# A change to a kernel

A Trainium2 kernel in raw Bass. Each change is traced through the code before it is run; then its result is given, and at the end why.

## The inputs

From the reference program:

~~~python
kernel_name = 'mk_recurrent_d1_jaxref_r8_9f6400'
~~~

The reference program's inputs, by name, type and shape:

~~~text
L0_attn_x: float32 [8, 256, 256]
L0_attn_w_dq: float32 [192, 256]
L0_attn_w_uq: float32 [256, 192]
L0_attn_w_dkv: float32 [64, 256]
L0_attn_w_uk: float32 [256, 64]
L0_attn_w_uv: float32 [256, 64]
L0_attn_w_qr: float32 [1024, 192]
L0_attn_w_kr: float32 [1024, 256]
L0_attn_w_out: float32 [256, 256]
L0_ffn_Wq: float32 [256, 256]
L0_ffn_Wk: float32 [256, 256]
L0_ffn_Wv: float32 [256, 256]
L0_ffn_Wo: float32 [256, 256]
L0_ffn_w_ln1: float32 [256]
L0_ffn_w_ln2: float32 [256]
L0_ffn_Wr: float32 [8, 256]
L0_ffn_Wg: float32 [8, 512, 256]
L0_ffn_Wu: float32 [8, 512, 256]
L0_ffn_Wd: float32 [8, 256, 512]
~~~

## The kernel

This version passes the check below. Parts that the changes do not touch are left out, as marked.

~~~python
from contextlib import ExitStack
import numpy as np
import concourse.bass as bass
from concourse import mybir
F32 = mybir.dt.float32
F32R = mybir.dt.float32r
BF16 = mybir.dt.bfloat16
U32 = mybir.dt.uint32
ALU = mybir.AluOpType
ACT = mybir.ActivationFunctionType
AX = mybir.AxisListType
P = 128
B, S, E = 8, 256, 256
H, D, RD = 16, 16, 64
CQ, CKV = 192, 64
NE, FF = 8, 512
T = B * S
TT = T // P
ET = E // P
HW = RD + D
MROW = HW
G = 4
NG = H // G
PADV = 32
ST = 64
MROW2 = 3 * D
V1 = D
QC, KC, VC = 0, H * HW, 2 * H * HW
Q2C = VC + H * D
V2C = Q2C + 2 * H * D
WC = V2C + H * D
# ... lines 32 to 37 stand in the diff
WG, WU, WD = 0, ET * FF, 2 * ET * FF
WE = WD + IT * E
def wait(engine, semaphore, value):
# ... lines 41 to 47 stand in the diff
            return stack.enter_context(nc.sbuf_tensor(name, shape, dt))
        def sem(name):
            return ctx.enter_context(nc.semaphore(name))
        xn = sb("xn", [P, TT, E])
        s_dram = nc.dram_tensor("mla_branch", (T, E), F32).ap()
        s_view = s_dram.rearrange("(t p) e -> p t e", p=P)
        idf = sb("idf", [P, P])
# ... lines 55 to 62 left out
        early = ExitStack()
        late = ExitStack()
        cos_t = sb("cos_t", [P, ET, HW], F32, early)
        sin_t = sb("sin_t", [P, ET, RD], F32, early)
        wh = sb("wh", [P, ET, WC], F32R, early)
        wl = sb("wl", [P, ET, WC], F32R, early)
        ln1 = sb("ln1", [P, ET], F32, early)
        xb = sb("xb", [P, 2, E], F32, early)
        rb = sb("rb", [P, 2], F32, early)
        xth = sb("xth", [P, ET, S], F32R, early)
        xtl = sb("xtl", [P, ET, S], F32R, early)
        tok = sb("tok", [P, 4, G, P], F32, early)
# ... lines 75 to 86 stand in the diff
        w_uqr_raw = sb("w_uqr_raw", [P, 2, H * HW], F32, prep)
        w_dq_raw = sb("w_dq_raw", [P, 2, E], F32, prep)
        w_dkv_raw = sb("w_dkv_raw", [CKV, E], F32, prep)
        w_ukv_raw = sb("w_ukv_raw", [CKV, 2 * H * D], F32, prep)
# ... lines 91 to 96 stand in the diff
        wo2 = sb("wo2", [P, ET, E], F32, late)
        qt2 = sb("qt2", [P, H, S], F32R, late)
        kt2 = sb("kt2", [P, H // 2, S], F32R, late)
        v2 = sb("v2", [P, 2, H, PADV], F32, late)
        ex = sb("ex", [P, 2 * G, 3 * P], F32, late)
        ov = sb("ov", [P, NG, S], F32, late)
        rec = sb("rec", [P, 2, H], F32, late)
        otk = sb("otk", [P, 2, H, D], F32, late)
# ... lines 105 to 111 stand in the diff
        raw = sb("raw", [P, 2, WE], F32, moe)
        weh = sb("weh", [P, 2, WE], F32R, moe)
        wel = sb("wel", [P, 2, WE], F32R, moe)
        x2h = sb("x2h", [P, ET, T], F32R, moe)
        x2l = sb("x2l", [P, ET, T], F32R, moe)
# ... lines 117 to 134 left out
        ps = [ctx.enter_context(nc.psum_tensor(f"ps{i}", [P, 512], F32)) for i in range(8)]
# ... lines 136 to 138 left out
        s_k = sem("constants_loaded")
        s_x = [sem("x_first_half_loaded"), sem("x_second_half_loaded")]
        cast = sem("masks_cast")
        clear = sem("pads_set")
# ... lines 143 to 159 left out
        roped = sem("rope_products")
# ... lines 161 to 168 left out
        mtr1 = sem("mla_max_transposed")
        mte1 = sem("mla_max_kept")
# ... lines 171 to 176 stand in the diff
        rc1 = sem("mla_reciprocal")
        on1 = sem("mla_heads_normalised")
        fb1 = sem("mla_heads_back")
        of1 = sem("mla_heads_back_kept")
        o1 = sem("mla_out")
# ... lines 182 to 188 stand in the diff
        tr2 = sem("mha_transposed")
        t2e = sem("mha_qk_kept")
        t2o = sem("mha_q_odd_kept")
        m2d = sem("mha_scores")
        mx2 = sem("mha_max")
        mtr2 = sem("mha_max_transposed")
        mte2 = sem("mha_max_kept")
        md2 = sem("mha_max_row")
        st2 = sem("mha_scores_t")
        ex2 = sem("mha_exp")
        pv2 = sem("mha_pv")
        ov2 = sem("mha_heads_kept")
# ... lines 201 to 206 left out
        x2d = sem("ffn_residual")
# ... lines 208 to 237 left out
        fin = sem("result_ready")
        s_out = sem("stored")
# ... lines 240 to 251 stand in the diff
        @block.sync
        def _(sp):
            for dst, src in ((w_dq_raw[0:P, 0, :], w_dq[0:P, :]), (w_dq_raw[0:CQ - P, 1, :], w_dq[P:CQ, :]),
                             (w_uqr_raw[0:P, 0, :], w_uqr[0:P, :]), (w_uqr_raw[0:CQ - P, 1, :], w_uqr[P:CQ, :]),
                             (w_dkv_raw[:, :], w_dkv), (w_ukv_raw[:, :], w_ukv)):
                sp.dma_start(dst, src).then_inc(s_lr, 16)
            for dst, src in ((w_cols_raw[:, :, :], w_cols.rearrange("(m p) n -> p m n", p=P)),
                             (ln1[:, :], w_ln1)):
                sp.dma_start(dst, src).then_inc(s_w, 16)
            for dst, src in ((ln2[:, :], w_ln2),
                             (wr[:, :, :], w_r.rearrange("(m p) n -> p m n", p=P)),
                             (wo1[:, :, :], w_out.rearrange("(m p) e -> p m e", p=P)),
                             (wo2[:, :, :], w_o.rearrange("(m p) e -> p m e", p=P))):
# ... lines 265 to 277 stand in the diff
            with sp.Fori(0, last) as b:
                row1(b)
# ... lines 280 to 283 left out
            def load(e, s):
                sp.dma_start(raw[:, s, :], w_experts[e, :, :]).then_inc(rawd[s], 16)
            sp.wait_ge(pv1, NG * B)
            load(0, 0)
            sp.dma_start(iot[:, :, :], experts_iota).then_inc(iotd, 16)
            load(1, 1)
            store_s(last)
            sp.wait_ge(x2d, B)
            sp.wait_ge(sst, 16 * B)
            sp.dma_start(xr[:, :, :], x.rearrange("(t p) e -> p t e", p=P)).then_inc(xrd, 16)
            sp.dma_start(s_tok[:, :, :], s_view).then_inc(xrd, 16)
            with sp.Fori(0, NE // 2 - 1) as i:
                for s in range(2):
                    sp.wait_ge(weld, 2 * i + s + 1)
                    sp.dma_start(raw[:, s, :],
# ... lines 299 to 301 left out
            for j in range(TT // 4):
                sp.wait_ge(fin, j + 1)
                sp.dma_start(o_v[:, 4 * j:4 * j + 4, :], xr[:, 4 * j:4 * j + 4, :]).then_inc(s_out, 16)
            sp.wait_ge(s_out, 16 * (TT // 4))
        @block.gpsimd
        def _(pool):
            nc.gpsimd.memset(mhalf[:, :], -0.5)
# ... lines 309 to 331 stand in the diff
        def order(step_proj, step_tr, after):
            for i in range(2 * 9 + 2):
# ... lines 334 to 339 left out
        def _(pe):
            def mm(o, a, m, start, stop, **k):
                return nc.tensor.matmul(o, a, m, start=start, stop=stop, skip_group_check=True, **k)
            pe.wait_ge(s_lr, 16 * 6)
            w = 0
            for m in range(ET):
                cols = slice(m * P, (m + 1) * P)
                for c in range(NG + 1):
                    if w >= 8:
                        pe.wait_ge(combl, w - 7)
                    if c < NG:
                        o = ps[w % 8][:, 0:CH]
                        mm(o, w_dq_raw[:, 0, cols], w_uqr_raw[:, 0, c * CH:(c + 1) * CH], True, False)
                        i = mm(o, w_dq_raw[0:CQ - P, 1, cols], w_uqr_raw[0:CQ - P, 1, c * CH:(c + 1) * CH],
# ... lines 354 to 366 left out
            def max_t(b, negm, mx, mtr):
                wait(pe, mx, 16 * b + H)
                for t in range(2):
                    i = nc.tensor.transpose(ps[2][0:H, t * P:(t + 1) * P], negm[:, t, :], idf[:, :])
                i.then_inc(mtr, 1)
            def project_heads(b, ov_, fa, on_, fb, of_, wo, od):
                def to_tokens():
                    wait(pe, ov_, NG * b + NG)
                    for tt in range(2):
                        for g in range(NG):
                            i = nc.tensor.transpose(ps[6 + tt][:, g * P:(g + 1) * P],
                                                    ov[:, g, tt * P:(tt + 1) * P], idf[:, :])
                    i.then_inc(fa, 1)
                def back():
                    wait(pe, on_, b + 1)
                    for e in range(ET):
                        for tt in range(2):
                            a = otk[:, tt, :, :].rearrange("p h c -> p (h c)")[:, e * P:(e + 1) * P]
                            i = nc.tensor.transpose(ps[6][:, (2 * e + tt) * P:(2 * e + tt + 1) * P], a, idf[:, :])
                    i.then_inc(fb, 1)
                def project():
                    wait(pe, of_, b + 1)
                    for tt in range(2):
                        for e in range(ET):
                            i = mm(ps[7][:, tt * E:(tt + 1) * E], otf[:, e, tt * P:(tt + 1) * P], wo[:, e, :],
# ... lines 392 to 394 left out
            def close1(b):
                return project_heads(b, ov1, fa1, on1, fb1, of1, wo1, o1)
# ... lines 397 to 403 stand in the diff
                        i = nc.tensor.transpose(ps[0][:, (2 * e + tt) * P:(2 * e + tt + 1) * P],
                                                xb[:, tt, e * P:(e + 1) * P], idf[:, :])
                i.then_inc(tr0, 1)
            def stage_p1(b, after):
                wait(pe, v2d, b)
                wait(pe, xtld, b + 1)
                def step_proj(i):
                    tt, c = i // 9, i % 9
                    if i >= 2:
# ... lines 413 to 415 left out
                        else:
                            wait(pe, roped, 16 * b + 8 * (j // 9) + j % 9 + 1)
# ... lines 418 to 420 left out
                    else:
                        proj(ps[i % 2][:, 0:H * D], VC, H * D, tt).then_inc(p1d, 1)
                def step_tr(i, n):
                    wait(pe, tokd, 16 * b + n + 1)
                    if n == 0:
                        wait(pe, mte2, b)
                    if n >= 2:
                        wait(pe, qke, 16 * b + n - 1)
                    for j in range(G):
                        t = nc.tensor.transpose(ps[2 + n % 2][:, j * P:(j + 1) * P], tok[:, n % 4, j, :],
                                                idf[:, :])
                    t.then_inc(tr1, 1)
                order(step_proj, step_tr, after)
            def project_qk2(b, tt):
# ... lines 435 to 441 stand in the diff
                proj(ps[1][:, 0:H * D], V2C, H * D, 0)
                proj(ps[1][:, H * D:2 * H * D], V2C, H * D, 1).then_inc(p2d, 1)
            def stage_p2(b, after):
                max_t(b, negm1, mx1, mtr1)
# ... lines 446 to 461 stand in the diff
                for t in range(2):
                    mm(o[:, t * S:(t + 1) * S], q[:, t * P:(t + 1) * P], k, True, False)
                    i = mm(o[:, 3 * P * t:3 * P * t + P], idb[:, :], maskb[:, 0, :], False, True)
# ... lines 465 to 477 left out
            def max2(b):
                def head(h):
                    if h == 0:
                        wait(pe, t2e, 8 * b + 8)
                        wait(pe, t2o, 4 * b + 4)
                    if h >= 2:
# ... lines 484 to 493 stand in the diff
                        wait(pe, ov_, NG * b + g - 1)
                    for k, (o0, e0, n) in enumerate(((0, P, S), (P, 0, P))):
                        for j in range(G):
                            h = G * g + j
                            i = mm(ps[6 + g % 2][PADV * j:PADV * (j + 1), o0:o0 + n], v[:, k, h, :],
                                   ex[:, h % (2 * G), e0:e0 + n], k == 0, k == 1, tile_position=(0, PADV * j))
                    i.then_inc(pv, 1)
                for h in range(H):
                    if h >= 2:
                        wait(pe, ex_, 16 * b + h - 1)
                    scores_t(h, ps[4 + h % 2]).then_inc(st, 1)
                    max_head(h)
                    if h >= G and h % G == G - 1:
                        values(h // G - 1)
# ... lines 508 to 517 stand in the diff
                mm(o[:, 2 * P:4 * P], kt2[:, h // 2, 0:P], qt2[:, h, :], True, False)
                return mm(o[:, 2 * P:3 * P], idb[:, :], maskb[:, 1, :], False, True)
            def stage_t1(b, after):
                def before_h0():
# ... lines 522 to 542 stand in the diff
                    to_tokens, back, project = close2(b - 1)
                    after2 = {0: to_tokens, 5: back}
# ... lines 545 to 549 left out
                if more:
                    to_tokens, back, project = close1(b)
                    stage_p1(b + 1, {0: lambda: max_t(b, negm2, mx2, mtr2), 1: to_tokens, 4: back, 7: project,
                                     17: lambda: project_qk2(b + 1, 0)})
                    stage_t2(b, max1(b + 1), next_mha(b + 1))
                else:
                    max_t(b, negm2, mx2, mtr2)
                    closing = dict(zip((0, 3, 5), close1(b)))
# ... lines 558 to 565 left out
                return ps[t % 4] if t < EARLY else ps[6 + t % 2]
            def route_transpose(t):
# ... lines 568 to 574 stand in the diff
                for e in range(ET):
                    i = nc.tensor.transpose(route_bank(t)[:, e * P:(e + 1) * P], xb2[:, t % 2, e * P:(e + 1) * P],
                                            idf[:, :])
                i.then_inc(tr3, 1)
            def route_logits(t):
                wait(pe, ytd, t + 1)
                for e in range(ET):
                    i = mm(route_bank(t)[:, E:E + NE], yt[:, t % 2, e, :], wr[:, e, :], e == 0, e == ET - 1)
                i.then_inc(lgd, 1)
            transpose_x(0)
            stage_p1(0, {17: lambda: project_qk2(0, 0)})
# ... lines 586 to 589 left out
            with pe.Fori(1, last) as b:
# ... lines 591 to 615 left out
            def expert(e, s, first, final):
# ... lines 617 to 632 left out
                with pe.Fori(1 if first else 0, NC - 1) as c:
# ... lines 634 to 642 left out
            with pe.Fori(1, NE // 2 - 1) as i:
# ... lines 644 to 648 left out
        def _(act):
            def copy(o, a):
                return nc.scalar.activation(o, a, ACT.Copy)
            for j in range(2):
# ... lines 653 to 659 stand in the diff
                for c in range(NG + 1):
                    w = (NG + 1) * m + c
                    act.wait_ge(comb, w + 1)
                    o = ps[w % 8]
                    if c < NG:
                        copy(wh[:, m, QC + c * CH:QC + (c + 1) * CH], o[:, 0:CH]).then_inc(combh, 1)
                    else:
                        copy(wh[:, m, KC:VC].rearrange("p (h c) -> p h c", h=H)[:, :, RD:HW],
                             o[:, 0:H * D].rearrange("p (h c) -> p h c", h=H))
                        copy(wh[:, m, VC:VC + H * D], o[:, H * D:2 * H * D]).then_inc(combh, 1)
            products_high(0)
            act.wait_ge(s_w, 16 * 2)
            for m in range(ET):
                copy(rope_part(wh, m), w_cols_raw[:, m, 0:H * RD].rearrange("p (h c) -> p h c", h=H)).then_inc(wfh, 1)
            products_high(1)
# ... lines 675 to 687 stand in the diff
            def rounded(b, g):
                wait(act, qke, 16 * b + 10 + 2 * (g // 2))
                wait(act, m1d, 16 * b + 2 * max(g - 1, 0))
                copy(kr[:, g % 2, :, :], kt[:, 2 * g:2 * g + 2, :]).then_inc(rkd, 1)
            def x_high(b):
                wait(act, tr0, b + 1)
                wait(act, p2d, 3 * b)
# ... lines 695 to 701 stand in the diff
                    if i % 9 == 8:
                        wait(act, p1d, 18 * b + i + 1)
                        copy(v1[:, i // 9, :, 0:D],
                             ps[i % 2][:, 0:H * D].rearrange("p (h c) -> p h c", h=H)).then_inc(v1d, 1)
                def step_tr(i, n):
                    wait(act, tr1, 16 * b + n + 1)
                    g, tt = n % 8 // 2, n // 8
# ... lines 709 to 720 stand in the diff
                for tt in range(2):
                    i = nc.scalar.activation(v2[:, tt, :, 0:D],
                                             ps[1][:, tt * H * D:(tt + 1) * H * D].rearrange("p (h c) -> p h c", h=H),
# ... lines 724 to 740 stand in the diff
                def keep(g):
                    if g == 0:
                        fa_before()
                    wait(act, pv, NG * b + g + 1)
                    copy(ov[:, g, :], ps[6 + g % 2][:, 0:S]).then_inc(ov_, 1)
                for h in range(H):
                    g = h // G
                    wait(act, st, 16 * b + h + 1)
                    if h % G == 0 and g >= 2:
                        wait(act, pv, NG * b + g - 1)
                    nc.scalar.activation(ex[:, h % (2 * G), :], ps[4 + h % 2][:, P:4 * P], ACT.Exp,
                                         scale=scale).then_inc(ex_, 1)
                    if h in (9, 13):
                        keep((h - 9) // G)
# ... lines 755 to 757 left out
            act.wait_ge(clear, 2)
            def batch(b, first, more):
# ... lines 760 to 763 left out
                exps(b, st1, ex1, pv1, ov1, lambda: wait(act, pv2, NG * b), lambda: wait(act, fa2, b),
                     float(HW) ** -0.5, after)
# ... lines 766 to 776 stand in the diff
                        keep_back(b, fb1, of1, o1)
                    after[3] = scaled3
                exps(b, st2, ex2, pv2, ov2, lambda: wait(act, pv1, NG * b + NG), lambda: wait(act, fa1, b + 1),
                     float(D) ** -0.5, after)
                if not more:
                    keep_back(b, fb2, of2, o2)
            def scaled(t):
# ... lines 784 to 787 left out
                for e in range(ET):
                    a = nc.scalar.activation(yt[:, t % 2, e, :], o[:, e * P:(e + 1) * P], ACT.Copy,
                                             scale=ln2[:, e:e + 1])
                a.then_inc(ytd, 1)
# ... lines 792 to 801 stand in the diff
            batch(last, False, False)
# ... lines 803 to 817 left out
            with act.Fori(2, NE * NC) as n:
# ... lines 819 to 824 left out
        def _(dve):
            def copy(o, a):
                return nc.vector.tensor_copy(o, a)
            def minus(o, a, b):
                return nc.vector.tensor_tensor(o, a, b.bitcast(F32), ALU.subtract)
# ... lines 830 to 841 left out
            def products_low(m):
                for c in range(NG + 1):
# ... lines 844 to 846 left out
                    if c < NG:
                        cs = slice(QC + c * CH, QC + (c + 1) * CH)
                        minus(wl[:, m, cs], o[:, 0:CH], wh[:, m, cs]).then_inc(combl, 1)
                    else:
# ... lines 851 to 853 left out
                        minus(wl[:, m, cs], o[:, H * D:2 * H * D], wh[:, m, cs]).then_inc(combl, 1)
            products_low(0)
            dve.wait_ge(powd, 1)
            nc.vector.tensor_tensor(msq[:, :], mv[:, :, 1], rstd[:, :], ALU.mult).then_inc(msd, 1)
            dve.wait_ge(msd, 1)
            nc.vector.tensor_tensor(msq[:, :], msq[:, :], rstd[:, :], ALU.mult).then_inc(msd, 1)
# ... lines 860 to 868 left out
            def mha_weights_low():
                for m in range(ET):
                    dve.wait_ge(wfh, ET + m + 1)
                    nc.vector.scalar_tensor_tensor(out=wl[:, m, Q2C:WC], in0=w_cols_raw[:, m, H * RD:],
                                                   scalar=ln1[:, m:m + 1], in1=wh[:, m, Q2C:WC].bitcast(F32),
                                                   op0=ALU.mult, op1=ALU.subtract).then_inc(wdone, 1)
            def copy_batch(b):
                wait(dve, tr0, b)
                copy(xb[:, :, :], xn[:, bass.ds(2 * b, 2), :]).then_inc(xbd, 1)
            def copy_rms1(b):
                wait(dve, v2d, b)
                copy(rb[:, :], rms1[:, bass.ds(2 * b, 2)]).then_inc(rbd, 1)
# ... lines 881 to 897 left out
            def keep_s(b):
                wait(dve, sst, 16 * b)
                copy(s_b[:, :, :].rearrange("p t e -> p (t e)"), ps[7][:, :]).then_inc(sd, 1)
            def keep_x2(b):
                a = xn[:, bass.ds(2 * b, 2), :]
                nc.vector.tensor_tensor(a, ps[7][:, :].rearrange("p (t e) -> p t e", t=2), a, ALU.add).then_inc(x2d, 1)
# ... lines 904 to 911 left out
            def stage_p1(b, after):
                for n in range(16):
# ... lines 914 to 918 left out
                    a = ps[i % 2][:, 0:CH].rearrange("p (h c) -> p h c", h=G)
                    nc.vector.tensor_tensor(tok[:, n % 4, :, 0:HW], a,
                                            cos_t[:, tt:tt + 1, :].broadcast_to([P, G, HW]), ALU.mult)
                    sw = a[:, :, 0:RD].rearrange("p h (s d) -> p h s d", s=2)[:, :, ::-1, :]
                    sn = sin_t[:, tt:tt + 1, :].broadcast_to([P, G, RD]).rearrange("p h (s d) -> p h s d", s=2)
                    nc.vector.tensor_tensor(swp[:, n % 2, :, :].rearrange("p h (s d) -> p h s d", s=2), sw, sn,
                                            ALU.mult).then_inc(roped, 1)
                    after.get(n, lambda: None)()
            def rounded(b, g):
                wait(dve, qke, 16 * b + 9 + 2 * (g // 2))
                wait(dve, m1d, 16 * b + 2 * max(g - 1, 0))
                copy(qr[:, g % 2, :, :], qt[:, 2 * g:2 * g + 2, :]).then_inc(rrd, 1)
            def stage_m1(b, after):
                wait(dve, mtr1, b)
                for h in range(H):
                    if h % 2 == 0 and 2 <= h < H - 2:
# ... lines 935 to 945 stand in the diff
                nc.vector.tensor_reduce(negm[:, 0, col:col + 1], o[:, 0:P], AX.X, ALU.max, negate=True)
# ... lines 947 to 978 stand in the diff
                if not more:
# ... lines 980 to 985 left out
                if more:
# ... lines 987 to 993 stand in the diff
                    scale_tokens(0)
# ... lines 995 to 1003 left out
            def stats_x2(b):
                dve.wait_ge(x2d, b + 1)
# ... lines 1006 to 1008 left out
            def mean_squares2(k):
# ... lines 1010 to 1014 left out
                nc.vector.tensor_tensor(msq[:, t], mv[:, t, 0], mv[:, t, 0], ALU.mult).then_inc(ms2, 1)
# ... lines 1016 to 1018 left out
            def scale_tokens(t):
                wait(dve, rm2, 1 if t < EARLY else 2)
                wait(dve, tr3, t - 1)
                nc.vector.tensor_scalar(xb2[:, t % 2, :], xn[:, t, :], rstd[:, t:t + 1], None,
                                        ALU.mult).then_inc(xb2d, 1)
            def keep_columns(t):
                wait(dve, ytd, t + 1)
                cs = slice(t * P, (t + 1) * P)
                copy(x2h[:, :, cs], yt[:, t % 2, :, :]).then_inc(x2hd, 1)
                wait(dve, x2hd, t + 1)
                minus(x2l[:, :, cs], yt[:, t % 2, :, :], x2h[:, :, cs]).then_inc(x2ld, 1)
            def keep_logits(t):
                wait(dve, lgd, t + 1)
# ... lines 1032 to 1037 stand in the diff
            mha_weights_low()
            later = {n: lambda n=n: normalised(n + 2).then_inc(xnd, 1) for n in range(TT - 2)}
            stage_p1(0, {**later, TT - 2: lambda: rounded(0, 0), TT - 1: lambda: rounded(0, 1)})
# ... lines 1041 to 1047 stand in the diff
            batch(last, False, False)
            PIECES = 4
            def split_piece(e, s, k):
                cs = slice(k * WE // PIECES, (k + 1) * WE // PIECES)
# ... lines 1052 to 1054 left out
                copy(weh[:, s, cs], raw[:, s, cs]).then_inc(wehd, 1)
                wait(dve, wehd, PIECES * e + k + 1)
                i = minus(wel[:, s, cs], raw[:, s, cs], weh[:, s, cs])
# ... lines 1058 to 1065 left out
            def gates():
                dve.wait_ge(top, 2 * TT)
                nc.vector.tensor_tensor(gate[:, 0, :], mx[:, :, 1], mx[:, :, 0], ALU.subtract).then_inc(gch, 1)
# ... lines 1069 to 1075 left out
                nc.vector.tensor_tensor(gate[:, 3, :], gate[:, 1, :], gate[:, 2, :], ALU.mult).then_inc(gch, 1)
                dve.wait_ge(gch, 4)
                dve.wait_ge(iotd, 16)
                for j in range(2):
                    nc.vector.tensor_tensor(pick[:, j, :, :], iot[:, :, :],
                                            ixf[:, :, j:j + 1].broadcast_to([P, TT, NE]), ALU.is_equal).then_inc(gch, 1)
                    dve.wait_ge(gch, 5 + 2 * j)
                    nc.vector.tensor_tensor(pick[:, j, :, :], pick[:, j, :, :],
                                            gate[:, 2 + j, :].unsqueeze(2).broadcast_to([P, TT, NE]),
                                            ALU.mult).then_inc(gch, 1)
# ... lines 1086 to 1089 left out
            def product(n, it):
                dve.wait_ge(ud, n + 1)
                dve.wait_ge(sgd, n + 1)
                nc.vector.tensor_tensor(hf[:, it % 2, :], ps[2 + it % 2][:, :], sg[:, it % 2, :],
                                        ALU.mult).then_inc(hfd, 1)
                dve.wait_ge(hfd, n + 1)
                copy(hh[:, it % 2, :], hf[:, it % 2, :]).then_inc(hhd, 1)
                dve.wait_ge(hhd, n + 1)
                minus(hl[:, it % 2, :], hf[:, it % 2, :], hh[:, it % 2, :]).then_inc(hld, 1)
            def add_y(e, c):
                dve.wait_ge(dd, 16 * e + 4 * c + 4)
                for t in range(TC // P):
                    a = xn[:, bass.ds(4 * c + t, 1), :].rearrange("p o e -> p (o e)")
                    w_ = cw[:, bass.ds(e, 1), bass.ds(4 * c + t, 1)].rearrange("p a b -> p (a b)")
                    i = nc.vector.scalar_tensor_tensor(out=a, in0=ps[4 + t // 2][:, (t % 2) * E:(t % 2 + 1) * E],
                                                       scalar=w_, in1=a, op0=ALU.mult, op1=ALU.add)
                i.then_inc(yd, 1)
            def expert(e, s, first, final):
                def chunk(c, n, between):
                    for it in range(1, IT):
                        product(n + it, it)
# ... lines 1111 to 1118 stand in the diff
                    with dve.Fori(c0 + 1, NC) as c:
                        chunk(c, 16 * e + 4 * c, lambda k: None)
                else:
                    with dve.Fori(0, NC - 1) as c:
# ... lines 1123 to 1155 left out
            for j in range(TT // 4):
                t = slice(4 * j, 4 * j + 4)
                dve.wait_ge(gld, j + 1)
                nc.vector.tensor_tensor(s_tok[:, t, :], s_tok[:, t, :], gl[:, :, :], ALU.mult).then_inc(mud, 1)
                dve.wait_ge(mud, j + 1)
                nc.vector.tensor_tensor(xr[:, t, :], xr[:, t, :], s_tok[:, t, :], ALU.add).then_inc(fin, 1)
def laid_out(f):
    a = {k: np.asarray(v) for k, v in f.items()}
    dt = np.float32
    def per_head(w, rows):
        return w.reshape(H, rows, w.shape[1])
    w_uqr = np.concatenate([per_head(a["L0_attn_w_qr"], RD), per_head(a["L0_attn_w_uq"], D)], 1).reshape(H * HW, CQ).T
    w_ukv = np.concatenate([a["L0_attn_w_uk"], a["L0_attn_w_uv"]], 0).T
    w_cols = np.concatenate([a["L0_attn_w_kr"], a["L0_ffn_Wq"], a["L0_ffn_Wk"], a["L0_ffn_Wv"]], 0).T
    def lhs(w):
        return w.T.reshape(ET, P, FF).transpose(1, 0, 2).reshape(P, ET * FF)
    experts = np.stack([np.concatenate([
        lhs(a["L0_ffn_Wg"][e]), lhs(a["L0_ffn_Wu"][e]),
        a["L0_ffn_Wd"][e].T.reshape(IT, P, E).transpose(1, 0, 2).reshape(P, IT * E)], 1) for e in range(NE)])
    pos = np.arange(S, dtype=dt)
    inv = (1.0 / 10000.0 ** (np.arange(0, RD, 2, dtype=dt) / RD)).astype(dt)
    ang = (pos[:, None] * inv[None, :]).astype(dt)
    c, s = np.cos(ang), np.sin(ang)
    cosines = np.concatenate([c, c, np.ones((S, D), dt)], 1).reshape(2, P, HW).transpose(1, 0, 2)
# ... lines 1180 to 1186 stand in the diff
        w_dkv=a["L0_attn_w_dkv"], w_ukv=w_ukv, w_out=a["L0_attn_w_out"].T, w_o=a["L0_ffn_Wo"].T,
        w_ln1=a["L0_ffn_w_ln1"].reshape(ET, P).T, w_ln2=a["L0_ffn_w_ln2"].reshape(ET, P).T,
        w_r=a["L0_ffn_Wr"].T, w_experts=experts, **{k: v.astype(dt) for k, v in consts.items()})
    return {k: np.ascontiguousarray(v) for k, v in r.items()}
def kernel(**inputs):
# ... lines 1192 to 1197 left out
    out = nc.dram_tensor("out_0", (T, E), F32, kind="ExternalOutput").ap()
    build(nc, out=out, **args)
    r = run_bass_kernel_spmd(nc, [{f"in_{k}": v for k, v in arrays.items()}], core_ids=[0])
    return r.results[0]["out_0"].reshape(B, S, E)
~~~

## The check

Each version is built for the chip and then run in the instruction-level simulator with its race detector on. The run must end, and the outputs must be finite and agree with the reference within bounds. A version can fail by a data race, a semaphore race, a deadlock, NaN or inf, wrong values, a read of memory that it has not written, or a refusal by the build. The simulator fills memory that was never written with NaN and refuses most reads of bytes that still belong to an earlier tile.

## Change 1, to the kernel above

~~~diff
--- before.py
+++ after.py
@@ -32,6 +32,7 @@
 CH = G * HW
 EPS = 1e-5
 BIG = -1e30
+BOUND = 1e30
 IT = FF // P
 TC = 512
 NC = T // TC
@@ -41,7 +42,7 @@
     if not isinstance(value, int) or value > 0:
         engine.wait_ge(semaphore, value)
 def build(nc, x, w_cols, w_dq, w_uqr, w_dkv, w_ukv, w_out, w_o, w_ln1, w_ln2, w_r, w_experts,
-          cosines, sines, ident, mask, mask_t, experts_iota, out):
+          cosines, sines, ident, mask, mask_t, seen_t, experts_iota, out):
     ctx = ExitStack()
     with ctx:
         def sb(name, shape, dt=F32, stack=ctx):
@@ -75,12 +76,10 @@
         swp = sb("swp", [P, 2, G, RD], F32, early)
         qr = sb("qr", [P, 2, 2, S], F32R, early)
         kr = sb("kr", [P, 2, 2, S], F32R, early)
-        y2 = sb("y2", [P, 2, H, D], F32, early)
-        qs = sb("qs", [P, H, ST], F32R, early)
-        ks = sb("ks", [P, H, ST], F32R, early)
+        qs = sb("qs", [P, 2, H, ST], F32R, early)
+        ks = sb("ks", [P, 2, H, ST], F32R, early)
         v1 = sb("v1", [P, 2, H, PADV], F32, early)
         negm1 = sb("negm1", [P, 2, H], F32, early)
-        mt1 = sb("mt1", [H, S], F32, early)
         prep = ExitStack()
         mask_f = sb("mask_f", [P, 2, P], F32, prep)
         w_cols_raw = sb("w_cols_raw", [P, ET, H * RD + 3 * E], F32, prep)
@@ -91,6 +90,7 @@
         prep.close()
         qt = sb("qt", [P, H, S], F32, early)
         kt = sb("kt", [P, H, S], F32, early)
+        seen = sb("seen", [P, 1, P], F32, late)
         idb = sb("idb", [P, P], BF16, late)
         maskb = sb("maskb", [P, 2, P], BF16, late)
         wo1 = sb("wo1", [P, ET, E], F32, late)
@@ -105,7 +105,7 @@
         otf = sb("otf", [P, ET, S], F32, late)
         s_b = sb("s_b", [P, 2, E], F32, late)
         negm2 = sb("negm2", [P, 2, H], F32, late)
-        mt2 = sb("mt2", [H, S], F32R, late)
+        mt = sb("mt", [H, S], F32R, late)
         late.close()
         early.close()
         moe = ExitStack()
@@ -171,6 +171,7 @@
         md1 = sem("mla_max_row")
         st1 = sem("mla_scores_t")
         ex1 = sem("mla_exp")
+        exm1 = sem("mla_exp_masked")
         pv1 = sem("mla_pv")
         ov1 = sem("mla_heads_kept")
         fa1 = sem("mla_heads_to_tokens")
@@ -182,7 +183,6 @@
         sd = sem("mla_out_kept")
         sst = sem("mla_out_stored")
         p2d = sem("mha_projected")
-        y2d = sem("mha_qk_scaled")
         v2d = sem("mha_v_kept")
         hi2 = sem("mha_qk_high")
         s2d = sem("mha_qk_stacked")
@@ -240,12 +240,13 @@
         last = B - 1
         N_DIRECT = 2 * ET
         N_COMB = ET * (NG + 1)
-        SPLIT_Q, SPLIT_K = 3, 7
         EARLY = TT - 2
         ROUTED = (slice(0, EARLY), slice(EARLY, TT))
         def normalised(t):
             return nc.vector.tensor_scalar(xn[:, t, :], xn[:, t, :], mv[:, t, 0:1], rstd[:, t:t + 1],
                                            ALU.subtract, ALU.mult)
+        def bank2(u):
+            return ps[(3, 2, 0)[u % 3]]
         def rope_part(w, m):
             return w[:, m, KC:VC].rearrange("p (h c) -> p h c", h=H)[:, :, 0:RD]
         block = ctx.enter_context(nc.Block())
@@ -265,13 +266,13 @@
                 sp.dma_start(dst, src).then_inc(s_c, 16)
             def row1(b):
                 sp.wait_ge(mte1, b + 1)
-                sp.dma_start(qt[MROW:MROW + 1, :, :], mt1[:, :]).then_inc(md1, 16)
+                sp.dma_start(qt[MROW:MROW + 1, :, :], mt[:, :].bitcast(F32)).then_inc(md1, 16)
             def row2(b):
                 sp.wait_ge(mte2, b + 1)
                 for e in range(2):
                     r = ST * e + MROW2
                     sp.dma_start(qt2[r:r + 1, e:H:2, :].bitcast(F32),
-                                 mt2[e * H // 2:(e + 1) * H // 2, :].bitcast(F32)).then_inc(md2, 16)
+                                 mt[e * H // 2:(e + 1) * H // 2, :].bitcast(F32)).then_inc(md2, 16)
             def store_s(b):
                 sp.wait_ge(sd, b + 1)
                 sp.dma_start(s_view[:, bass.ds(2 * b, 2), :], s_b[:, :, :]).then_inc(sst, 16)
@@ -309,23 +310,26 @@
             nc.gpsimd.memset(tok[:, :, :, RD:P], 0.0)
             nc.gpsimd.memset(v1[:, :, :, :], 0.0)
             nc.gpsimd.memset(v2[:, :, :, :], 0.0)
-            nc.gpsimd.memset(ks[:, :, :].bitcast(F32), 0.0)
-            nc.gpsimd.memset(qs[:, :, :].bitcast(F32), 0.0).then_inc(clear, 1)
+            nc.gpsimd.memset(ks[:, :, :, :].bitcast(F32), 0.0)
+            nc.gpsimd.memset(qs[:, :, :, :].bitcast(F32), 0.0).then_inc(clear, 1)
             pool.wait_ge(clear, 1)
             nc.gpsimd.memset(v1[:, :, :, V1:V1 + 1], 1.0)
             nc.gpsimd.memset(v2[:, :, :, V1:V1 + 1], 1.0)
             nc.gpsimd.memset(tok[:, 1:4:2, :, MROW:MROW + 1], 1.0)
-            nc.gpsimd.memset(ks[:, :, MROW2:MROW2 + 1].bitcast(F32), 1.0)
+            nc.gpsimd.memset(ks[:, :, :, MROW2:MROW2 + 1].bitcast(F32), 1.0)
             nc.gpsimd.memset(qt2[:, :, :].bitcast(F32), 0.0).then_inc(clear, 1)
             pool.wait_ge(st_b, TT + 1)
             nc.gpsimd.tensor_tensor(rstd[:, :], msq[:, :], mhalf[:, :], ALU.pow).then_inc(powd, 1)
             pool.wait_ge(msd, 3)
             nc.gpsimd.tensor_tensor(rms1[:, :], msq[:, :], mhalf[:, :], ALU.pow).then_inc(rmd, 1)
-            with pool.Fori(0, B) as b:
+            def rope_sums(b):
                 for n in range(2 * 2 * NG):
-                    pool.wait_ge(roped, 16 * b + n + 1)
+                    wait(pool, roped, 16 * b + n + 1)
                     t = tok[:, n % 4, :, 0:RD]
                     nc.gpsimd.tensor_tensor(t, t, swp[:, n % 2, :, :], ALU.add).then_inc(tokd, 1)
+            rope_sums(0)
+            with pool.Fori(1, B) as b:
+                rope_sums(b)
             for k, t in enumerate(ROUTED):
                 pool.wait_ge(ms2, 2 * k + 2)
                 nc.gpsimd.tensor_tensor(rstd[:, t], msq[:, t], mhalf[:, t], ALU.pow).then_inc(rm2, 1)
@@ -397,7 +401,7 @@
             def close2(b):
                 return project_heads(b, ov2, fa2, on2, fb2, of2, wo2, o2)
             def transpose_x(b):
-                wait(pe, y2d, 2 * b)
+                wait(pe, t2e, 8 * b)
                 wait(pe, xbd, b + 1)
                 for e in range(ET):
                     for tt in range(2):
@@ -435,7 +439,7 @@
                 if tt == 0:
                     wait(pe, roped, 16 * b + 16)
                 else:
-                    wait(pe, y2d, 2 * b + 1)
+                    wait(pe, s2d, 4 * b + 2)
                 proj(ps[0][:, :], Q2C, 2 * H * D, tt).then_inc(p2d, 1)
             def project_v2(b):
                 wait(pe, v1d, 2 * b + 2)
@@ -446,16 +450,16 @@
                 for u in range(8):
                     if u == 1:
                         wait(pe, mte1, b + 1)
-                    if u % 2 == 0:
-                        wait(pe, s2d, 4 * b + u // 2 + 1)
-                    if u >= 2:
-                        wait(pe, t2e, 8 * b + u - 1)
-                        if (u - 2) % 4 < 2:
-                            wait(pe, t2o, 4 * b + 2 * ((u - 2) // 4) + u % 2 + 1)
-                    a = (qs, ks)[u % 4 // 2][:, :, :].rearrange("p h c -> p (h c)").bitcast(F32)
+                    if u % 4 == 0:
+                        wait(pe, s2d, 4 * b + u // 2 + 2)
+                    if u >= 3:
+                        wait(pe, t2e, 8 * b + u - 2)
+                        if (u - 3) % 2 == 0:
+                            wait(pe, t2o, 4 * b + (u - 3) // 2 + 1)
+                    a = (qs, ks)[u % 2][:, u // 4, :, :].rearrange("p h c -> p (h c)").bitcast(F32)
                     for j in range(4):
-                        p0 = (4 * (u % 2) + j) * P
-                        i = nc.tensor.transpose(ps[3 - u % 2][:, j * P:(j + 1) * P], a[:, p0:p0 + P], idf[:, :])
+                        p0 = (4 * (u // 2 % 2) + j) * P
+                        i = nc.tensor.transpose(bank2(u)[:, j * P:(j + 1) * P], a[:, p0:p0 + P], idf[:, :])
                     i.then_inc(tr2, 1)
                     after.get(u, lambda: None)()
             def raw_scores(o, q, k):
@@ -484,10 +488,10 @@
                         wait(pe, mx2, 16 * b + h - 1)
                     raw_scores(ps[2 + h % 2], qt2[:, h, :], kt2[:, h // 2, :]).then_inc(m2d, 1)
                 return head
-            def heads(b, scores_t, st, ex_, pv, ov_, v, before_h0, before_pv0, max_head, after):
+            def heads(b, scores_t, st, ex_, exm, pv, ov_, v, before_h0, before_pv0, max_head, after):
                 before_h0()
                 def values(g):
-                    wait(pe, ex_, 16 * b + G * (g + 1))
+                    wait(pe, exm, 16 * b + G * (g + 1))
                     if g == 0:
                         before_pv0()
                     if g >= 2:
@@ -508,10 +512,8 @@
                     after.get(h, lambda: None)()
                 values(NG - 1)
             def scores1(h, o):
-                mm(o[:, P:2 * P], kt[:, h, P:S], qt[:, h, P:S], True, False)
-                mm(o[:, P:2 * P], idb[:, :], maskb[:, 1, :], False, True)
-                mm(o[:, 2 * P:4 * P], kt[:, h, 0:P], qt[:, h, :], True, False)
-                return mm(o[:, 2 * P:3 * P], idb[:, :], maskb[:, 1, :], False, True)
+                mm(o[:, P:2 * P], kt[:, h, P:S], qt[:, h, P:S], True, True)
+                return mm(o[:, 2 * P:4 * P], kt[:, h, 0:P], qt[:, h, :], True, True)
             def scores2(h, o):
                 mm(o[:, 0:2 * P], kt2[:, h // 2, P:S], qt2[:, h, :], True, False)
                 mm(o[:, P:2 * P], idb[:, :], maskb[:, 1, :], False, True)
@@ -522,21 +524,21 @@
                     wait(pe, ex2, 16 * b)
                     wait(pe, md1, 16 * b + 16)
                     wait(pe, v1d, 2 * b + 2)
-                heads(b, scores1, st1, ex1, pv1, ov1, v1, before_h0, lambda: wait(pe, x2d, b), max2(b), after)
+                heads(b, scores1, st1, ex1, exm1, pv1, ov1, v1, before_h0, lambda: wait(pe, x2d, b), max2(b), after)
             def stage_t2(b, max_head, after):
                 def before_h0():
                     wait(pe, ex1, 16 * b + 16)
                     wait(pe, md2, 32 * b + 32)
                     wait(pe, v2d, b + 1)
-                heads(b, scores2, st2, ex2, pv2, ov2, v2, before_h0, lambda: wait(pe, sd, b + 1), max_head, after)
+                heads(b, scores2, st2, ex2, ex2, pv2, ov2, v2, before_h0, lambda: wait(pe, sd, b + 1), max_head, after)
             pe.wait_ge(s_c, 16 * 4)
-            pe.wait_ge(s_k, 16 * 5)
+            pe.wait_ge(s_k, 16 * 6)
             pe.wait_ge(clear, 2)
             pe.wait_ge(cast, 2)
             pe.wait_ge(combl, N_COMB)
             pe.wait_ge(wdone, ET)
             def next_mha(b):
-                return {2: lambda: project_v2(b), 6: lambda: project_qk2(b, 1)}
+                return {2: lambda: project_v2(b), 5: lambda: project_qk2(b, 1)}
             def batch(b, first, more):
                 after2, after1 = {}, {}
                 if not first:
@@ -568,7 +570,7 @@
                 wait(pe, xb2d, t + 1)
                 if t == 0:
                     wait(pe, mte2, B)
-                    wait(pe, y2d, 2 * B)
+                    wait(pe, t2e, 8 * B)
                     wait(pe, v2d, B)
                 if t < EARLY:
                     wait(pe, lgk, t - 3)
@@ -653,7 +655,7 @@
                 t = slice(TT // 2 * j, TT // 2 * (j + 1))
                 act.dma_start(xn[:, t, :], x.rearrange("(t p) e -> p t e", p=P)[:, t, :]).then_inc(s_x[j], 16)
                 if j == 0:
-                    for dst, src in ((idf[:, :], ident), (mask_f[:, 0, :], mask), (mask_f[:, 1, :], mask_t),
+                    for dst, src in ((idf[:, :], ident), (mask_f[:, 0, :], mask), (mask_f[:, 1, :], mask_t), (seen[:, 0, :], seen_t),
                                      (cos_t[:, :, :], cosines), (sin_t[:, :, :], sines)):
                         act.dma_start(dst, src).then_inc(s_k, 16)
             def products_high(m):
@@ -675,13 +677,17 @@
             for m in range(ET):
                 nc.scalar.activation(wh[:, m, Q2C:WC], w_cols_raw[:, m, H * RD:], ACT.Copy,
                                      scale=ln1[:, m:m + 1]).then_inc(wfh, 1)
-            act.wait_ge(s_k, 16 * 5)
+            act.wait_ge(s_k, 16 * 6)
             copy(idb[:, :], idf[:, :]).then_inc(cast, 1)
             copy(maskb[:, :, :], mask_f[:, :, :]).then_inc(cast, 1)
-            def max_t(b, mt, mtr, md, mte, k):
-                wait(act, mtr, b + 1)
-                wait(act, md, k * b)
-                copy(mt[:, :], ps[2][0:H, 0:S]).then_inc(mte, 1)
+            def max_t1(b):
+                wait(act, mtr1, b + 1)
+                wait(act, md2, 32 * b)
+                copy(mt[:, :].bitcast(F32), ps[2][0:H, 0:S]).then_inc(mte1, 1)
+            def max_t2(b):
+                wait(act, mtr2, b + 1)
+                wait(act, md1, 16 * b + 16)
+                copy(mt[:, :], ps[2][0:H, 0:S]).then_inc(mte2, 1)
             def keep_back(b, fb, of_, od):
                 wait(act, fb, b + 1)
                 copy(otf[:, :, :].rearrange("p e t -> p (e t)"), ps[6][:, :]).then_inc(of_, 1)
@@ -695,7 +701,7 @@
                 copy(xth[:, :, :].rearrange("p e t -> p (e t)"), ps[0][:, :]).then_inc(xthd, 1)
             def stage_p1(b, after):
                 if not isinstance(b, int) or b > 0:
-                    max_t(b - 1, mt2, mtr2, md2, mte2, 32)
+                    max_t2(b - 1)
                 wait(act, st1, 16 * b)
                 wait(act, pv1, NG * b)
                 def step_proj(i):
@@ -709,12 +715,13 @@
                     copy((qt, kt)[n % 2][:, G * g:G * (g + 1), tt * P:(tt + 1) * P],
                          ps[2 + n % 2][:, :].rearrange("p (h t) -> p h t", h=G)).then_inc(qke, 1)
                 order(step_proj, step_tr, after)
-            def scale_qk2(b, tt):
+            def qk2_high(b, tt):
                 wait(act, rbd, b + 1)
                 wait(act, p2d, 3 * b + 1 + 2 * tt)
-                wait(act, s2d, 4 * b + 2 * tt)
-                nc.scalar.activation(y2[:, :, :, :].rearrange("p a h c -> p (a h c)"), ps[0][:, :],
-                                     ACT.Copy, scale=rb[:, tt:tt + 1]).then_inc(y2d, 1)
+                for a, o in enumerate((qs, ks)):
+                    nc.scalar.activation(o[:, tt, :, 0:D],
+                                         ps[0][:, a * H * D:(a + 1) * H * D].rearrange("p (h c) -> p h c", h=H),
+                                         ACT.Copy, scale=rb[:, tt:tt + 1]).then_inc(hi2, 1)
             def keep_v2(b):
                 wait(act, p2d, 3 * b + 2)
                 wait(act, pv2, NG * b)
@@ -724,17 +731,17 @@
                                              ACT.Copy, scale=rb[:, tt:tt + 1])
                 i.then_inc(v2d, 1)
             def stage_p2(b, after):
-                max_t(b, mt1, mtr1, md1, mte1, 16)
+                max_t1(b)
                 wait(act, st2, 16 * b)
                 for u in range(8):
                     wait(act, tr2, 8 * b + u + 1)
                     t = slice(u // 4 * P, (u // 4 + 1) * P)
-                    a = ps[3 - u % 2][:, :].rearrange("p (h t) -> p h t", h=4)
-                    if u % 4 < 2:
-                        h0 = 8 * (u % 2)
+                    a = bank2(u)[:, :].rearrange("p (h t) -> p h t", h=4)
+                    if u % 2 == 0:
+                        h0 = 8 * (u // 2 % 2)
                         copy(qt2[0:ST, h0:h0 + 8:2, t], a[0:ST, :, :]).then_inc(t2e, 1)
                     else:
-                        copy(kt2[:, 4 * (u % 2):4 * (u % 2) + 4, t], a).then_inc(t2e, 1)
+                        copy(kt2[:, 4 * (u // 2 % 2):4 * (u // 2 % 2) + 4, t], a).then_inc(t2e, 1)
                     after.get(u, lambda: None)()
             def exps(b, st, ex_, pv, ov_, pv_before, fa_before, scale, after):
                 pv_before()
@@ -766,11 +773,11 @@
                 if more:
                     stage_p1(b + 1, {4: lambda: keep_back(b, fb1, of1, o1), 14: lambda: rounded(b + 1, 0),
                                      16: lambda: rounded(b + 1, 1)})
-                    scale_qk2(b + 1, 0)
+                    qk2_high(b + 1, 0)
                     after = {h: lambda h=h: rounded(b + 1, h // 2 + 1) for h in range(2, H - 2, 2)}
-                    after[SPLIT_K + 2] = lambda: scale_qk2(b + 1, 1)
+                    after[7] = lambda: qk2_high(b + 1, 1)
                 else:
-                    max_t(b, mt2, mtr2, md2, mte2, 32)
+                    max_t2(b)
                     after = {h: lambda h=h: scaled(h) for h in range(EARLY)}
                     def scaled3():
                         scaled(3)
@@ -792,10 +799,11 @@
             x_high(0)
             act.wait_ge(wdone, N_DIRECT)
             stage_p1(0, {14: lambda: rounded(0, 0), 16: lambda: rounded(0, 1)})
-            scale_qk2(0, 0)
+            qk2_high(0, 0)
             for g in range(2, H // 2):
                 rounded(0, g)
-            scale_qk2(0, 1)
+                if g == 5:
+                    qk2_high(0, 1)
             batch(0, True, True)
             with act.Fori(1, last) as b:
                 batch(b, False, True)
@@ -935,11 +943,21 @@
                         rounded(b, h // 2 + 1)
                     maxima(b, h, h, negm1, m1d, mx1)
                     after.get(h, lambda: None)()
+            def splits(b):
+                return {1: lambda: split2(b, 0, 0), 3: lambda: split2(b, 0, 1),
+                        9: lambda: split2(b, 1, 0), 11: lambda: split2(b, 1, 1)}
+            def causal(b, h):
+                wait(dve, ex1, 16 * b + h + 1)
+                a = ex[:, h % (2 * G), 0:2 * P].rearrange("p (a q) -> p a q", a=2)
+                nc.vector.tensor_tensor(a, a, seen[:, 0:1, :].broadcast_to([P, 2, P]), ALU.min).then_inc(exm1, 1)
             def stage_m2(b, after):
                 wait(dve, mtr2, b)
                 for h in range(H):
                     maxima(b, h, (h % 2) * (H // 2) + h // 2, negm2, m2d, mx2)
+                    if h > 0:
+                        causal(b, h - 1)
                     after.get(h, lambda: None)()
+                causal(b, H - 1)
             def maxima(b, h, col, negm, md, mx):
                 wait(dve, md, 16 * b + h + 1)
                 o = ps[2 + h % 2]
@@ -947,32 +965,29 @@
                 nc.vector.tensor_reduce(negm[:, 1, col:col + 1], o[:, S:2 * S], AX.X, ALU.max,
                                         negate=True).then_inc(mx, 1)
             def split2(b, tt, a):
-                n = 4 * b + 2 * tt + a + 1
-                wait(dve, y2d, 2 * b + tt + 1)
-                wait(dve, tr2, 8 * b + 2 * (a + 1) * tt)
-                o, y = (qs, ks)[a], y2[:, a, :, :]
-                copies, low = (((0, 1), 2), ((0, 2), 1))[a]
-                for c in copies:
-                    i = copy(o[:, :, c * D:(c + 1) * D], y)
-                i.then_inc(hi2, 1)
-                wait(dve, hi2, n)
-                minus(o[:, :, low * D:(low + 1) * D], y, o[:, :, 0:D]).then_inc(s2d, 1)
-            def odd_heads(b, u):
-                wait(dve, tr2, 8 * b + u + 1)
-                t = slice(u // 4 * P, (u // 4 + 1) * P)
-                h0 = 8 * (u % 2)
+                wait(dve, hi2, 4 * b + 2 * tt + a + 1)
+                o = (qs, ks)[a][:, tt, :, :]
+                again, low = ((1, 2), (2, 1))[a]
+                copy(o[:, :, again * D:(again + 1) * D], o[:, :, 0:D])
+                nc.vector.scalar_tensor_tensor(
+                    out=o[:, :, low * D:(low + 1) * D],
+                    in0=ps[0][:, a * H * D:(a + 1) * H * D].rearrange("p (h c) -> p h c", h=H),
+                    scalar=rb[:, tt:tt + 1], in1=o[:, :, 0:D].bitcast(F32),
+                    op0=ALU.mult, op1=ALU.subtract).then_inc(s2d, 1)
+            def odd_heads(b, i):
+                wait(dve, tr2, 8 * b + 2 * i + 1)
+                t = slice(i // 2 * P, (i // 2 + 1) * P)
+                h0 = 8 * (i % 2)
                 copy(qt2[ST:P, h0 + 1:h0 + 8:2, t],
-                     ps[3 - u % 2][ST:P, :].rearrange("p (h t) -> p h t", h=4)).then_inc(t2o, 1)
+                     bank2(2 * i)[ST:P, :].rearrange("p (h t) -> p h t", h=4)).then_inc(t2o, 1)
             def batch(b, first, more):
                 normalise, kept = ((lambda: None),) * 2 if first else close2(b - 1)
                 wait(dve, st2, 16 * b)
                 odd_heads(b, 0)
                 odd_heads(b, 1)
-                split2(b, 1, 0)
                 normalise()
-                split2(b, 1, 1)
-                odd_heads(b, 4)
-                odd_heads(b, 5)
+                odd_heads(b, 2)
+                odd_heads(b, 3)
                 after = {2: kept}
                 if not first:
                     after[4] = lambda: stats_x2(b - 1)
@@ -987,7 +1002,7 @@
                     normalise, kept = close1(b)
                     stage_p1(b + 1, {1: normalise, 7: kept, 12: lambda: rounded(b + 1, 0),
                                      14: lambda: rounded(b + 1, 1)})
-                    stage_m1(b + 1, {SPLIT_Q: lambda: split2(b + 1, 0, 0), SPLIT_K: lambda: split2(b + 1, 0, 1)})
+                    stage_m1(b + 1, splits(b + 1))
                 else:
                     dve.wait_ge(pv1, NG * B)
                     normalise, kept = close1(b)
@@ -1032,6 +1047,7 @@
                 o = ps[t % 4] if t < EARLY else ps[6 + t % 2]
                 copy(lg[:, t, :], o[:, E:E + NE]).then_inc(lgk, 1)
             dve.wait_ge(xnd, 2)
+            dve.wait_ge(s_k, 16 * 6)
             dve.wait_ge(clear, 2)
             copy_batch(0)
             x_low(0)
@@ -1041,7 +1057,7 @@
             dve.wait_ge(rmd, 1)
             copy_rms1(0)
             dve.wait_ge(xnd, TT)
-            stage_m1(0, {SPLIT_Q: lambda: split2(0, 0, 0), SPLIT_K: lambda: split2(0, 0, 1)})
+            stage_m1(0, splits(0))
             batch(0, True, True)
             with dve.Fori(1, last) as b:
                 batch(b, False, True)
@@ -1111,8 +1127,8 @@
                         between(it - 1)
                     if not (final and isinstance(c, int)):
                         product(n + IT, 0)
+                    add_y(e, c)
                     between(IT - 1)
-                    add_y(e, c)
                 if not final:
                     c0 = 1 if first else 0
                     chunk(c0, 16 * e + 4 * c0, lambda k: split_piece(e + 1, 1 - s, k))
@@ -1180,7 +1196,7 @@
     sines = np.concatenate([-s, s], 1).reshape(2, P, RD).transpose(1, 0, 2)
     i = np.arange(P)
     mask = np.where(i[None, :] > i[:, None], BIG, 0.0)
-    consts = dict(cosines=cosines, sines=sines, ident=np.eye(P), mask=mask, mask_t=mask.T,
+    consts = dict(cosines=cosines, sines=sines, ident=np.eye(P), mask=mask, mask_t=mask.T, seen_t=np.where(i[:, None] > i[None, :], 0.0, BOUND),
                   experts_iota=np.broadcast_to(np.arange(NE), (P, TT, NE)))
     r = dict(
         x=a["L0_attn_x"].reshape(T, E), w_cols=w_cols, w_dq=a["L0_attn_w_dq"], w_uqr=w_uqr,
~~~

### Trace

1. Hunks in order.
- `BOUND`, `seen_t`: new constant and input.
- SBUF: `y2`, `mt1` go, `qs`/`ks` gain a tt axis, `seen` joins `late`, `mt2` becomes `mt`.
- Semaphores: `exm1` added, `y2d` dropped.
- `bank2(u)`: banks 3, 2, 0 in rotation for the MHA transposes.
- SP: `row1`/`row2` read `mt`.
- Pool: 4-D memsets; rope loop peeled.
- PE: `transpose_x`, `project_qk2`, `stage_p2`, `heads` (`exm`), `scores1` without mask matmuls, `s_k` 16*6, `next_mha` slot 6 to 5, route wait.
- ACT: `seen` DMA, `max_t1`/`max_t2`, `qk2_high`, new u mapping.
- DVE: `splits`, `causal`, `split2` from PSUM, `odd_heads`, `s_k` wait, `add_y` before `between`.

2. Space, in bytes per partition. Early through `negm1` is 103696: `wh`+`wl` 57344, `qs`+`ks` 16384, `tok` 8192, the rest 21776. Adding `qt`+`kt` 32768 gives 136464. Late is 57856 with `seen` 512 and `mt` 1024. With `xn` 16384 and `idf` 512 the sum is 211216, against about 212,800. That leaves about 1,600 for lines 55 to 62, which are left out. Statistics of 16 tiles and small weights could fit, but the printed lines do not settle it.

3. Does the early `seen` DMA hit `prep` bytes? `prep` holds 1024+14336+10240+2048+1024+2048 = 30720 and starts where `qt` starts. `qt`+`kt` cover 32768, so `seen` begins beyond it.

4. `s_k`: the DMAs are idf, two masks, seen, cos, sin, six in all, so 96. PE, ACT and DVE wait for 16*6. DVE's wait precedes `stage_m2`, the first read of `seen`.

5. `mt` sharing. `max_t1(b)` waits `md2` 32b, so `row2(b-1)` has read `mt`. `max_t2(b)` waits `md1` 16b+16, so `row1(b)` has read it. b=0: `max_t1` has no `md2` wait, and `max_t2` needs 16. b=1: `max_t1` needs 32, already required by `stage_t2(0)`, whose exps precede it on ACT. No cycle arises.

6. Mask. `scores1` puts keys on partitions and queries on columns. ex columns 0:P are keys P:S with queries P:S, P:2P are keys 0:P with queries 0:P, both diagonal blocks. `causal` takes the min of 0:2P with 0 where key > query, else 1e30. Visible exponentials are at most about 1, so they survive; a large masked one becomes 0. `values` waits `exm` 16b+G(g+1); for MHA `exm` is `ex2`.

7. Could `causal` block? PE's `values(0)` at h=7 needs exm1 16b+4, from `causal(b, 3)` after `maxima(4)`; PE has issued head 7 by then. `values(1)` at h=11 needs `causal(7)` after maxima 8. ACT's h=8 needs pv1 4b+1, given by PE at h=7. The tail `causal(b, H - 1)` serves `values(3)`. All advance, and slot reuse stays behind `pv`.

8. `bank2`: u=0..7 use banks 3,2,0,3,2,0,3,2. u=3 waits t2e 8b+1 and t2o 4b+1 (reader of u=0). u=5 waits t2e 8b+3 and t2o 4b+2 (u=2). u=6 waits t2e 8b+4. u=7 waits t2e 8b+5, t2o 4b+3 (u=4). `max2` at h=0 waits for 8 and 4. Mapping: u even is q, `h0 = 8 * (u // 2 % 2)`, and `odd_heads(i)` takes u=2i; chunks of two heads agree with `qt2` and `kt2`.

9. u=2 writes ps[0], last holding `project_qk2(b,1)`, while u=0 waits only s2d 4b+2. Are the reads of `split2(b,1,*)` finished? They sit after maxima 9 and 11, and `max_t` at the head of `stage_p2` waits mx1 16b+16, from maxima 15. The Trainium skill calls the VectorE queue strict FIFO, and these reductions follow the splits in it. ACT's reads precede `hi2`, which the splits waited on. u=1's bank 2 is held by `mte1` b+1.

10. `split2` progress. For tt=0 at h=1, 3: `hi2` comes from `qk2_high` after p2d 3b+1, sent in `stage_p1` slot 17. `project_qk2(b,1)` at head 5 waits s2d 4b+2, set after maxima 3. ACT's `after[7]` waits p2d 3b+3, sent by then; DVE waits at 9 and 11. In the preamble g=5 waits m1d 8, and PE needs that rounding only for head 10. Lines 586 to 589 are left out, though they evidently drive these heads.

11. Writers and readers of `qs`. ACT writes [0:D] after its own wait tr2 8b+8 of the previous batch, and after `clear` 2. DVE fills the slots (1,2) for q and (2,1) for k as before. Slot 48 of `ks` keeps 1.0 by memset. `rb` feeds ACT and DVE, and `copy_rms1` waits `v2d`. `scalar_tensor_tensor` has one PSUM tensor input, which is legal.

12. Bank sharing: ACT increments `hi2` after a=0 and reads the other half of ps[0] for a=1, while `split2(b,tt,0)` needs only 4b+2tt+1. So ACT and DVE may read ps[0] on the same quadrants at once. The Trainium skill's PSUM page counts read against read, at disjoint columns too, as a collision. Nothing printed orders ACT's a=1 read against DVE's a=0 read. An SBUF copy on DVE comes first, which shortens but does not remove the window. No bytes are written by either, so values and ordinary read-write ordering stay intact. Whether the check flags two reads is not shown.

13. `transpose_x(b)` waits t2e 8b, covering u=5 in ps[0]; DVE's read of u=2 was waited on at u=5. Its call inside `batch` is left out; called before `stage_p2` ends, it would block. Slots 0 and 5 of `after2` are taken by `to_tokens` and `back`. The route start waits t2e 8B, which also covers the route's use of ps[0].

14. `add_y` ahead of `between(IT - 1)`: in chunk `c0`, the one whose `between` is a split, dd 16e+4c+4 depends on chunk c of expert e, not on the split of e+1; the order of `wehd` increments is kept. The peeled `rope_sums(0)` then 1..B gives the same counts.

15. Weighing. No wrong count or value appears. The riskiest new write is u=2 into ps[0], closed by `wait(pe, mx, 16 * b + H)`. Open remain the read-read overlap on ps[0], the tight space sum and the unseen call of `transpose_x`. The overlap writes nothing, so a pass is the likelier forecast, with a bank-conflict report as the main alternative.

Verdict before the run: it passes the check (chance of passing: 67 in 100).

### Result

The version failed with a data race.

~~~text
PsumBankConflict: PSUM bank conflict (core 0): DVE READ(ps0) and the earlier Activation READ(ps0) both use PSUM bank 0, partitions 0-31, and nothing orders them: the earlier instruction is Activation instruction #49 and engine DVE is only synchronized with Activation instructions through #48.
Prior Instruction I-4683 : ACT Activation out=[dt.float32r@ks_set:[[2048, 128], [64, 16], [1, 16]]] in=[dt.float32@ps0_set+256:[[512, 128], [1, 256]], 0, dt.float32@rb_set:[[2, 128], [1, 1]], 0] func=ActivationFunctionType.Copy  update:S[mha_qk_high]++1
Current Instruction I-5778 : DVE TensorScalarPtr out=[dt.float32r@qs_set+32:[[2048, 128], [64, 16], [1, 16]]] in=[dt.float32@ps0_set:[[512, 128], [1, 256]], dt.float32@rb_set:[[2, 128], [1, 1]], dt.float32@qs_set:[[2048, 128], [64, 16], [1, 16]]] op0=AluOpType.mult reverse0=False op1=AluOpType.subtract reverse1=False apply_transpose=False is_tensor_scalar_addr=False is_scalar_tensor_tensor=True is_tensor_tensor_scan=False negate_second_output=False  update:S[mha_qk_stacked]++1
~~~

## Trying a fix

Step 12 found this. I-4683 is `qk2_high` with a=1 (`ks`, ps0+256), Activation #49; I-5778 is `split2(b, tt, 0)`, whose `hi2` count 4b+2tt+1 reaches only #48. Waiting for 4b+2tt+2 puts both ACT reads before either DVE read, for both tt.

~~~diff
--- before.py
+++ after.py
@@ -966,5 +966,5 @@
                                         negate=True).then_inc(mx, 1)
             def split2(b, tt, a):
-                wait(dve, hi2, 4 * b + 2 * tt + a + 1)
+                wait(dve, hi2, 4 * b + 2 * tt + 2)
                 o = (qs, ks)[a][:, tt, :, :]
                 again, low = ((1, 2), (2, 1))[a]
~~~

Both `hi2` increments come from consecutive ACT instructions of one `qk2_high` call, so the larger count needs no DVE progress between them and adds no cycle. `project_qk2(b, 1)` still waits for s2d 4b+2, which keeps the tt=1 increments behind the tt=0 waits. In `odd_heads`, DVE and ACT read different quadrants. No space is added. The remaining risk is a later fault that the first stop hid, in the mask, the bank rotation or left-out lines. Chance of passing: 83 in 100.

The patched version passed the check.

The run confirms that `wait(dve, hi2, 4 * b + 2 * tt + 2)` orders the reads and that the check finds no second fault behind the first; the patched version was not run on a chip. It cures the fault. Given up is the overlap of the q half's `copy`, which touches SBUF alone and needs just ACT's a=0 result, with ACT's a=1 read. The k half's count is unchanged, and the printed lines show no other place to mend.

## Why change 1 failed

The Trainium skill's PSUM page decides the case: ScalarE and VectorE reads of one bank and quadrant collide even at disjoint columns, raising an error and mostly returning wrong data. A run on a chip could go wrong in this way if the two reads fall together in time; no such run is shown. Before the change, `scale_qk2` alone read the projected q and k out of the bank, and `split2` took its input from `y2` in SBUF.

The trace in hindsight. Step 12 reached the exact pair: "Nothing printed orders ACT's a=1 read against DVE's a=0 read." It then set this aside with "Whether the check flags two reads is not shown", and step 15 ranked it below a pass because "The overlap writes nothing".

The first of these two remarks is true of the check as printed, and it is true that the overlap writes nothing, but neither was ground for a pass. The PSUM page cited in that very step says reads against reads are included. The remark that values stay intact also contradicts that page, on which colliding readers mostly get wrong data. Step 15's "No wrong count or value appears" is false as well: the `hi2` count for a=0 is one short of covering ACT's second read. Two increments per `qk2_high` against a wait that counts one of them settle this before any run.

The space doubt of step 2 came to nothing: the failing version was built and run, and the patched version, with the same space, passed.

To carry over. When a change makes a second engine read or write a PSUM bank directly, check that each of its accesses is ordered, before or after, against every access of another engine to that bank and quadrant, reads at disjoint columns included. A wait for the one instruction whose result it uses may not cover the others.
